# A change to a kernel

A Trainium2 kernel in raw Bass. Each change is traced through the code before it is run; then its result is given, and at the end why.

## The inputs

From the reference program:

~~~python
kernel_name = 'mk_gnn_preln_d1_gnn_r32_f0fe2a'
~~~

The reference program's inputs, by name, type and shape:

~~~text
x: float32 [50000, 160]
src: int32 [25000]
dst: int32 [25000]
edge_attr_32: float32 [25000, 32]
node_vec1: float32 [50000, 1]
L0_gnn_W1: float32 [64, 8, 64]
L0_gnn_W2: float32 [32, 8, 64]
L0_gnn_W3: float32 [64, 8, 32]
L0_gnn_W4: float32 [32, 8, 32]
L0_gnn_Wm: float32 [160, 160]
L0_gnn_bm: float32 [160]
L0_gnn_Wu: float32 [320, 160]
L0_gnn_bu: float32 [160]
~~~

## The kernel

This version passes the check below.

~~~python
import numpy as np
import concourse.bass as bass
from concourse import mybir
from contextlib import ExitStack
N_NODES, N_EDGES = 50000, 25000
D, DE = 160, 32
MUL0, MUL1, MB = 64, 32, 8
P = 128
EPS = 1e-5
RPP = 8
GROUP = P * RPP
NG = -(-N_NODES // GROUP)
TAIL_ROWS = N_NODES - (NG - 1) * GROUP
TAIL_P = TAIL_ROWS // RPP
TAIL_A = TAIL_P // 16 * 16
XS = 4
TPC = 4
CHUNK = TPC * P
NC = -(-N_EDGES // CHUNK)
E_PAD = NC * CHUNK
OUT_ROWS = N_NODES + P
C_S1 = 1.0 / np.sqrt(2.0) / np.sqrt(MUL0 * MB)
C_S2 = 1.0 / np.sqrt(2.0) / (np.sqrt(3.0) * np.sqrt(MUL1 * MB))
C_V1 = 1.0 / np.sqrt(2.0) / np.sqrt(MUL0 * MB)
C_V2 = 1.0 / np.sqrt(2.0) / np.sqrt(MUL1 * MB)
def gnn_program(nc, x, dst_cols, src_cols, src_rows, attr_t, w1, w2, w3, w4, wm_t, bm, wu_top,
                wu_bot, bu, eye, eye160, delta, earlier, spare, out):
    f32, i32 = mybir.dt.float32, mybir.dt.int32
    ALU, ACT = mybir.AluOpType, mybir.ActivationFunctionType
    ctx = ExitStack()
    def sb(name, shape, dt=f32):
        return ctx.enter_context(nc.sbuf_tensor(name, shape, dt))
    def sem(name):
        return ctx.enter_context(nc.semaphore(name))
    with ctx:
        bank = [ctx.enter_context(nc.psum_tensor(f"bank{i}", [P, 512], f32)) for i in range(8)]
        ident = sb("ident", [P, P])
        deltas = sb("deltas", [P, MUL1])
        before = sb("before", [P, P])
        spare_row = sb("spare_row", [P, 1])
        w1_raw, w1_sb = sb("w1_raw", [P, 4, MUL0]), sb("w1_sb", [P, 4, MUL0])
        w2_raw, w2_sb = sb("w2_raw", [P, 2, MUL0]), sb("w2_sb", [P, 2, MUL0])
        w3_raw, w3_sb = sb("w3_raw", [MUL0, 2, P]), sb("w3_sb", [MUL0, 2, P])
        w4_raw, w4_sb = sb("w4_raw", [P, 2, MUL1]), sb("w4_sb", [P, 2, MUL1])
        wmT_a, wmT_b = sb("wmT_a", [P, D + 1]), sb("wmT_b", [D - P, D + 1])
        wub_a, wub_b = sb("wub_a", [P, D]), sb("wub_b", [D - P, D])
        wc_s, wc_v = sb("wc_s", [P, D]), sb("wc_v", [3 * MUL1 + 1, D])
        wut_raw_a, wut_a = sb("wut_raw_a", [P, 2, D]), sb("wut_a", [P, 2, D])
        wut_raw_b, wut_b = sb("wut_raw_b", [P, D]), sb("wut_b", [P, D])
        eps_ap = sb("eps_ap", [P, 1])
        eye_a, eye_b = sb("eye_a", [P, 2, D]), sb("eye_b", [P, D])
        x_sb = sb("x_sb", [P, XS, RPP, D])
        y_sb = sb("y_sb", [P, 2, RPP, D])
        hn = sb("hn", [P, 2, RPP // 2, 384])
        hT_a, hT_b = sb("hT_a", [P, 2, 512]), sb("hT_b", [P, 2, 256])
        bst = sb("bst", [P, RPP, 6])
        mv = sb("mv", [P, RPP, 2])
        std = sb("std", [P, RPP])
        r0, r1, r2 = sb("r0", [P, RPP]), sb("r1", [P, RPP]), sb("r2", [P, RPP])
        rstd = sb("rstd", [P, 2, RPP])
        nbias = sb("nbias", [P, 2, RPP])
        dst_sb = sb("dst_sb", [P, 2, TPC], i32)
        src_sb = sb("src_sb", [P, 2, TPC], i32)
        src_f = sb("src_f", [P, TPC])
        src_row = sb("src_row", [P, 2, CHUNK], i32)
        attr = sb("attr", [P, 2, 8, CHUNK])
        xg = sb("xg", [P, 2, TPC, D])
        hg = sb("hg", [P, 2, TPC, 5, 4, 32])
        xsT = sb("xsT", [MUL0, CHUNK])
        xv2 = sb("xv2", [P, CHUNK])
        p_xs = sb("p_xs", [P, 2, 2, CHUNK])
        p_v2 = sb("p_v2", [P, 3, 2, CHUNK])
        p_d = sb("p_d", [P, 3, 2, CHUNK])
        p_y = sb("p_y", [P, 2, 3, CHUNK])
        equal = sb("equal", [P, 2, TPC, P])
        scrap = sb("scrap", [P, TPC, P])
        n_before = sb("n_before", [P, TPC])
        to_spare = sb("to_spare", [P, TPC])
        shift = sb("shift", [P, TPC])
        row_f = sb("row_f", [P, 2, TPC])
        row_i = sb("row_i", [P, 2, TPC], i32)
        tp_s = sb("tp_s", [P, CHUNK])
        tp_v = sb("tp_v", [3 * MUL1 + 1, CHUNK])
        raw_msg = sb("raw_msg", [P, TPC, D])
        msg = sb("msg", [P, 2, TPC, D])
        zero_rows = sb("zero_rows", [P, D])
        w_in = sem("w_in")
        w_ready = sem("w_ready")
        wc_mm = sem("wc_mm")
        x_in = [sem(f"x_in{s}") for s in range(XS)]
        y_out = [sem(f"y_out{s}") for s in range(2)]
        stats_done, mv_ready, std_ready = sem("stats_done"), sem("mv_ready"), sem("std_ready")
        rstd_step, norm_ready = sem("rstd_step"), sem("norm_ready")
        h_ready, hT_full, hT_ready, out_full, y_ready = (
            sem(n) for n in ("h_ready", "hT_full", "hT_ready", "out_full", "y_ready"))
        prep = sem("prep")
        dst_in = [sem(f"dst_in{s}") for s in range(2)]
        src_in = [sem(f"src_in{s}") for s in range(2)]
        attr_in = [sem(f"attr_in{s}") for s in range(2)]
        xg_in = [sem(f"xg_in{s}") for s in range(2)]
        g_stats, g_mv, g_std, g_step, g_norm, g_h = (
            sem(n) for n in ("g_stats", "g_mv", "g_std", "g_step", "g_norm", "g_h"))
        front_full, taken = sem("front_full"), sem("taken")
        s_full, v_full, raw_full, msg_full = (sem(n) for n in ("s_full", "v_full", "raw_full", "msg_full"))
        xsT_ready, xv2_ready, s_ready, v_ready, raw_ready, msg_ready = (
            sem(n) for n in ("xsT_ready", "xv2_ready", "s_ready", "v_ready", "raw_ready", "msg_ready"))
        pool_d1, pool_d = sem("pool_d1"), sem("pool_d")
        eq_ready, eq_step, row_ready = sem("eq_ready"), sem("eq_step"), sem("row_ready")
        spare_in = sem("spare_in")
        added = sem("added")
        msg_free = sem("msg_free")
        passed_dve, passed_pool = sem("passed_dve"), sem("passed_pool")
        N_W = 24
        block = ctx.enter_context(nc.Block())
        def bcast(ap, shape):
            return ap.broadcast_to(shape)
        def hg_block(s, t, n):
            return hg[:, s, t, n].rearrange("p b a -> p (b a)")
        def hg_scalars(s, t):
            return hg[:, s, t].rearrange("p n b a -> p (n b a)")[:, 96:96 + P]
        def rows_of(dram, g):
            return dram[bass.ds(g * GROUP, GROUP), :].rearrange("(p r) d -> p r d", r=RPP)
        TB = (NG - 1) * GROUP
        def tail_of(dram, p0, p1):
            return dram[TB + p0 * RPP:TB + p1 * RPP, :].rearrange("(p r) d -> p r d", r=RPP)
        @block.sync
        def _(sp):
            loads = [
                (ident[:], eye), (deltas[:], delta), (before[:], earlier), (spare_row[:], spare),
                (w1_raw[:], w1), (w2_raw[:], w2), (w3_raw[:], w3), (w4_raw[:], w4),
                (wmT_a[:, 0:D], wm_t[0:P, :]), (wmT_b[:, 0:D], wm_t[P:D, :]),
                (wmT_a[:, D:D + 1], bm[0:P, :]), (wmT_b[:, D:D + 1], bm[P:D, :]),
                (wub_a[:], wu_bot[0:P, :]), (wub_b[:], wu_bot[P:D, :]),
                (wut_raw_a[:, 0], wu_top[0:P, :]), (wut_raw_a[:, 1], wu_top[D - P:D, :]),
                (eye_a[:, 0], eye160[0:P, :]), (eye_a[:, 1], eye160[D - P:D, :]),
                (wut_raw_b[0:32, :], wu_top[P:D, :]), (wut_raw_b[32:33, :], bu),
                (wut_raw_b[64:65, :], bu), (wut_raw_b[96:P, :], wu_top[0:32, :]),
                (eye_b[0:32, :], eye160[P:D, :]), (eye_b[96:P, :], eye160[0:32, :]),
            ]
            assert len(loads) == N_W
            sp.wait_ge(prep, 1)
            sp.dma_start(x_sb[:, 0], rows_of(x, 0)).then_inc(x_in[0], 16)
            for dst, src in loads:
                sp.dma_start(dst, src).then_inc(w_in, 16)
            for g in range(1, XS):
                sp.dma_start(x_sb[:, g], rows_of(x, g)).then_inc(x_in[g], 16)
            def store(g, j):
                sp.wait_ge(y_ready, (g + 1) * 4)
                sp.dma_start(rows_of(out, g), y_sb[:, j % 2]).then_inc(y_out[j % 2], 16)
            def load(g, j):
                sp.dma_start(x_sb[:, j % XS], rows_of(x, g)).then_inc(x_in[j % XS], 16)
            with sp.Fori(0, (NG - 5) // XS) as q:
                for j in range(XS):
                    store(q * XS + j, j)
                    load(q * XS + j + XS, j)
            for g in range(NG - 5, NG - 1):
                store(g, g)
                if g + XS == NG - 1:
                    sp.dma_start(x_sb[0:TAIL_A, g % XS], tail_of(x, 0, TAIL_A)).then_inc(x_in[g % XS], 16)
                    sp.dma_start(x_sb[TAIL_A:TAIL_P, g % XS], tail_of(x, TAIL_A, TAIL_P)).then_inc(x_in[g % XS], 16)
            sp.wait_ge(y_ready, NG * 4)
            s = (NG - 1) % 2
            sp.dma_start(tail_of(out, 0, TAIL_A), y_sb[0:TAIL_A, s]).then_inc(y_out[s], 16)
            sp.dma_start(tail_of(out, TAIL_A, TAIL_P), y_sb[TAIL_A:TAIL_P, s]).then_inc(y_out[s], 16)
            def edge_load(c, j, gathered=None, reused=True, paced=True):
                s, z = j % 2, (j + 1) % 2
                if gathered is not None:
                    sp.wait_ge(xg_in[z], gathered)
                    sp.dma_start(dst_sb[:, z], dst_cols[c + 1]).then_inc(dst_in[z], 16)
                if reused:
                    sp.wait_ge(row_ready, c - 1)
                sp.dma_start(src_sb[:, s], src_cols[c]).then_inc(src_in[s], 16)
                sp.dma_start(src_row[:, s], src_rows[c].partition_broadcast(P)).then_inc(src_in[s], 16)
                if reused:
                    sp.wait_ge(taken, 6 * (c - 1))
                    sp.wait_ge(pool_d, c - 1)
                for b in range(4):
                    if paced and b:
                        sp.wait_ge(added, 64 * (c - 3) + 16 * b + 16)
                    sp.dma_start(attr[32 * b:32 * b + 32, s], attr_t[c, b].partition_broadcast(32)).then_inc(attr_in[s], 16)
            for c in range(2):
                sp.dma_start(dst_sb[:, c], dst_cols[c]).then_inc(dst_in[c], 16)
            edge_load(0, 0, reused=False, paced=False)
            edge_load(1, 1, 64, reused=False, paced=False)
            edge_load(2, 2, 64, paced=False)
            with sp.Fori(0, (NC - 5) // 2) as m:
                edge_load(2 * m + 3, 3, 64 * m + 128)
                edge_load(2 * m + 4, 4, 64 * m + 128)
            edge_load(NC - 2, NC - 2, 64 * (NC // 2))
            edge_load(NC - 1, NC - 1)
            sp.wait_ge(added, 16 * (1 + TPC * NC))
        @block.tensor
        def _(pe):
            pe.wait_ge(w_in, 16 * N_W)
            for rows, o, p0 in ((slice(0, MUL0), bank[4], 0), (slice(0, MUL0), bank[6], MUL0),
                                (slice(MUL0, D + 1), bank[5], 0)):
                p1 = p0 + rows.stop - rows.start
                nc.tensor.matmul(o[p0:p1, 0:D], wmT_a[:, rows], wub_a[:], start=True, stop=False)
                nc.tensor.matmul(o[p0:p1, 0:D], wmT_b[:, rows], wub_b[:], start=False, stop=True).then_inc(wc_mm, 1)
            pe.wait_ge(w_ready, 9)
            def transpose_half(n, s, half):
                pe.wait_ge(h_ready, n + 1)
                ta, tb = bank[half], bank[2 + half]
                for pair in range(2):
                    h2 = hn[:, s, 2 * half + pair]
                    nc.tensor.transpose(ta[:, 2 * pair * P:2 * pair * P + P], h2[:, 0:P], ident[:])
                    nc.tensor.transpose(ta[:, 2 * pair * P + P:2 * pair * P + 2 * P], h2[:, 2 * P:3 * P], ident[:])
                    last = nc.tensor.transpose(tb[:, pair * P:pair * P + P], h2[:, P:2 * P], ident[:])
                last.then_inc(hT_full, 1)
            def update_half(n, half, first=False):
                pe.wait_ge(hT_ready, n + 1)
                for t in range(2):
                    if not first:
                        pe.wait_ge(y_ready, 2 * n + t - 3)
                    o = bank[4 + 2 * half + t]
                    for pair in range(2):
                        tt, k0 = 2 * pair + t, 64 * t
                        nc.tensor.matmul(o[:, pair * D:pair * D + D], hT_a[:, half, tt * P:tt * P + P], wut_a[:, t],
                                         start=(pair == 0), stop=False, skip_group_check=True)
                        last = nc.tensor.matmul(
                            o[:, pair * D:pair * D + D], hT_b[k0:k0 + 64, half, pair * P:pair * P + P],
                            wut_b[k0:k0 + 64, :], start=False, stop=(pair == 1), skip_group_check=True)
                    last.then_inc(out_full, 1)
            def node_group(g, j):
                transpose_half(2 * g, j % 2, 0)
                update_half(2 * g - 1, 1)
                transpose_half(2 * g + 1, j % 2, 1)
                update_half(2 * g, 0)
            transpose_half(0, 0, 0)
            transpose_half(1, 0, 1)
            update_half(0, 0, first=True)
            transpose_half(2, 1, 0)
            update_half(1, 1, first=True)
            transpose_half(3, 1, 1)
            update_half(2, 0)
            with pe.Fori(0, (NG - 3) // 2) as q:
                node_group(2 * q + 2, 2)
                node_group(2 * q + 3, 3)
            node_group(NG - 1, NG - 1)
            update_half(2 * NG - 1, 1)
            pe.wait_ge(y_ready, 4 * NG)
            def front_x(s, pos, n):
                for t in range(TPC):
                    lhs = hg_scalars(s, t) if n is None else hg_block(s, t, n)
                    last = nc.tensor.transpose(bank[pos % 4][:, t * P:t * P + P], lhs, ident[:])
                last.then_inc(front_full, 1)
            def front_y(pos, j):
                nc.tensor.matmul(bank[pos % 4][:], w3_sb[:, j, :], xsT[:], start=True, stop=True).then_inc(front_full, 1)
            def scalars(w, n, p, first=False, last=False):
                for j in range(2):
                    mm = nc.tensor.matmul(bank[4][MUL0 * j:MUL0 * j + MUL0, :], w[:, n(j), :], p[:, j, :],
                                          start=first, stop=last)
                if last:
                    mm.then_inc(s_full, 1)
            def vectors(w, p, first=False, last=False):
                for i in range(3):
                    mm = nc.tensor.matmul(bank[5][MUL1 * i:MUL1 * i + MUL1, :], w, p(i), start=first, stop=last)
                return mm
            def messages(half):
                for u in range(2):
                    t = 2 * half + u
                    nc.tensor.matmul(bank[6][:, u * D:u * D + D], tp_s[:, t * P:t * P + P], wc_s[:],
                                     start=(u == 0), stop=False, skip_group_check=True)
                    mm = nc.tensor.matmul(bank[6][:, u * D:u * D + D], tp_v[:, t * P:t * P + P], wc_v[:],
                                          start=False, stop=(u == 1), skip_group_check=True)
                mm.then_inc(raw_full, 1)
            def merge(half, z):
                for u in range(2):
                    t = 2 * half + u
                    mm = nc.tensor.matmul(bank[7][:, u * D:u * D + D], equal[:, z, t, :], raw_msg[:, t, :],
                                          start=(u == 0), stop=(u == 1), skip_group_check=True)
                mm.then_inc(msg_full, 1)
            def edge_chunk(k, j, front=True, back=True):
                s, z = j % 2, (j + 1) % 2
                if front:
                    pe.wait_ge(g_h, k + 1)
                    if back:
                        pe.wait_ge(taken, 6 * k - 2)
                    front_x(s, 0, None)
                    if back:
                        pe.wait_ge(xv2_ready, k)
                        pe.wait_ge(taken, 6 * k - 1)
                    front_x(s, 1, 0)
                    front_x(s, 2, 1)
                if back:
                    pe.wait_ge(pool_d, k)
                    scalars(w2_sb, lambda j: j, p_d[:, 2], last=True)
                if front:
                    if back:
                        pe.wait_ge(taken, 6 * k)
                    front_x(s, 3, 2)
                if back:
                    pe.wait_ge(taken, 6 * k)
                    pe.wait_ge(v_ready, k)
                    vectors(deltas[:], lambda i: p_y[:, 0, i], first=True)
                    vectors(deltas[:], lambda i: p_y[:, 1, i])
                    vectors(w4_sb[:, 0, :], lambda i: p_v2[:, i, 0])
                    vectors(w4_sb[:, 1, :], lambda i: p_v2[:, i, 1], last=True).then_inc(v_full, 1)
                if front:
                    pe.wait_ge(taken, 6 * k + 1)
                    pe.wait_ge(s_ready, k + 1)
                    scalars(w1_sb, lambda j: j, p_xs[:, 0], first=True)
                    pe.wait_ge(xsT_ready, k + 1)
                    front_x(s, 4, 3)
                    pe.wait_ge(taken, 6 * k + 2)
                    scalars(w1_sb, lambda j: 2 + j, p_xs[:, 1])
                    front_x(s, 5, 4)
                if back:
                    pe.wait_ge(s_ready, k + 1)
                    pe.wait_ge(v_ready, k + 1)
                    pe.wait_ge(raw_ready, 2 * k)
                    messages(0)
                if front:
                    front_y(6, 0)
                    pe.wait_ge(taken, 6 * k + 3)
                    scalars(w2_sb, lambda j: j, p_d[:, 0])
                if back:
                    pe.wait_ge(eq_ready, k)
                    pe.wait_ge(raw_ready, 2 * k + 1)
                    pe.wait_ge(msg_ready, 2 * k)
                    merge(0, z)
                    messages(1)
                if front:
                    front_y(7, 1)
                    pe.wait_ge(taken, 6 * k + 4)
                    scalars(w2_sb, lambda j: j, p_d[:, 1])
                if back:
                    pe.wait_ge(raw_ready, 2 * k + 2)
                    pe.wait_ge(msg_ready, 2 * k + 1)
                    merge(1, z)
            edge_chunk(0, 0, back=False)
            with pe.Fori(0, (NC - 1) // 2) as m:
                edge_chunk(2 * m + 1, 1)
                edge_chunk(2 * m + 2, 2)
            edge_chunk(NC, NC, front=False)
        @block.scalar
        def _(act):
            act.wait_ge(w_in, 16 * N_W)
            nc.scalar.activation(w1_sb[:], w1_raw[:], ACT.Copy, scale=float(C_S1)).then_inc(w_ready, 1)
            nc.scalar.activation(w2_sb[:], w2_raw[:], ACT.Copy, scale=float(C_S2)).then_inc(w_ready, 1)
            nc.scalar.activation(w3_sb[:], w3_raw[:], ACT.Copy, scale=float(C_V1)).then_inc(w_ready, 1)
            nc.scalar.activation(w4_sb[:], w4_raw[:], ACT.Copy, scale=float(C_V2)).then_inc(w_ready, 1)
            act.wait_ge(wc_mm, 3)
            nc.scalar.activation(wc_s[0:MUL0], bank[4][0:MUL0, 0:D], ACT.Copy).then_inc(w_ready, 1)
            nc.scalar.activation(wc_s[MUL0:P], bank[6][MUL0:P, 0:D], ACT.Copy).then_inc(w_ready, 1)
            nc.scalar.activation(wc_v[:], bank[5][0:3 * MUL1 + 1, 0:D], ACT.Copy).then_inc(w_ready, 1)
            def node_sqrt(g):
                act.wait_ge(mv_ready, g + 1)
                nc.scalar.activation(std[:], mv[:, :, 1], ACT.Sqrt, bias=eps_ap[:]).then_inc(std_ready, 1)
            def node_norm(g, j, half):
                s = j % 2
                act.wait_ge(norm_ready, g + 1)
                for t in range(4 * half, 4 * half + 4):
                    at = 224 * (t % 2)
                    last = nc.scalar.activation(hn[:, s, t // 2, at:at + D], x_sb[:, j % XS, t], ACT.Relu,
                                                bias=nbias[:, s, t:t + 1], scale=rstd[:, s, t:t + 1])
                last.then_inc(h_ready, 1)
            def node_evac(n, half):
                act.wait_ge(hT_full, n + 1)
                nc.scalar.activation(hT_a[:, half], bank[half][:], ACT.Copy)
                nc.scalar.activation(hT_b[:, half], bank[2 + half][:, 0:256], ACT.Copy).then_inc(hT_ready, 1)
            def node_group(g, j, norm_next=True, sqrt_next=True):
                node_norm(g, j, 1)
                node_evac(2 * g, 0)
                if norm_next:
                    node_norm(g + 1, j + 1, 0)
                if sqrt_next:
                    node_sqrt(g + 2)
                node_evac(2 * g + 1, 1)
            act.wait_ge(prep, 2)
            node_sqrt(0)
            node_norm(0, 0, 0)
            node_sqrt(1)
            node_group(0, 0)
            with act.Fori(0, (NG - 5) // 4) as q:
                for j in range(1, 5):
                    node_group(4 * q + j, j)
            for g in range(NG - 4, NG):
                node_group(g, g, norm_next=g + 1 < NG, sqrt_next=g + 2 < NG)
            def edge_sqrt(c):
                act.wait_ge(g_mv, c + 1)
                nc.scalar.activation(std[:, 0:TPC], mv[:, 0:TPC, 1], ACT.Sqrt, bias=eps_ap[:]).then_inc(g_std, 1)
            def edge_norm(c, j, tiles, free=True):
                s = j % 2
                if tiles[0] == 0:
                    act.wait_ge(g_norm, c + 1)
                    if free:
                        act.wait_ge(front_full, 8 * c - 10)
                for t in tiles:
                    norm = dict(bias=nbias[:, s, t:t + 1], scale=rstd[:, s, t:t + 1])
                    sc = xg[:, s, t, 0:MUL0].rearrange("p (n a) -> p n a", n=2)
                    vc = xg[:, s, t, MUL0:D].rearrange("p (a i) -> p i a", i=3)
                    nc.scalar.activation(hg[:, s, t, 0:2], sc.unsqueeze(2).broadcast_to([P, 2, 4, 32]), ACT.Relu, **norm)
                    last = nc.scalar.activation(hg[:, s, t, 2:5], vc.unsqueeze(2).broadcast_to([P, 3, 4, 32]), ACT.Relu, **norm)
                if t == TPC - 1:
                    last.then_inc(g_h, 1)
            def raw_out(k, half):
                act.wait_ge(raw_full, 2 * k - 1 + half)
                nc.scalar.activation(raw_msg[:, 2 * half:2 * half + 2],
                                     bank[6][:, 0:2 * D].rearrange("p (t d) -> p t d", t=2),
                                     ACT.Copy).then_inc(raw_ready, 1)
            def msg_out(k, z, half):
                act.wait_ge(msg_full, 2 * k - 1 + half)
                if half == 0:
                    act.wait_ge(msg_free, k)
                    act.wait_ge(row_ready, k)
                    nc.scalar.activation(row_i[:, z], row_f[:, z], ACT.Copy)
                nc.scalar.activation(
                    msg[:, z, 2 * half:2 * half + 2], bank[7][:, 0:2 * D].rearrange("p (t d) -> p t d", t=2),
                    ACT.Copy).then_inc(msg_ready, 1)
            def edge_chunk(k, j, front=True, back=True, ahead=True):
                s, z = j % 2, (j + 1) % 2
                if front:
                    act.wait_ge(front_full, 8 * k + 1)
                    nc.scalar.activation(xsT[:], bank[0][0:MUL0, :], ACT.Copy).then_inc(xsT_ready, 1)
                if back:
                    act.wait_ge(s_full, k)
                    nc.scalar.activation(tp_s[:], bank[4][:], ACT.Copy).then_inc(s_ready, 1)
                if ahead:
                    edge_sqrt(k + 1)
                if back:
                    act.wait_ge(v_full, k)
                    nc.scalar.activation(tp_v[0:3 * MUL1], bank[5][0:3 * MUL1, :], ACT.Copy).then_inc(v_ready, 1)
                if ahead:
                    edge_norm(k + 1, j + 1, [0], free=back)
                if front:
                    act.wait_ge(front_full, 8 * k + 6)
                    if back:
                        act.wait_ge(pool_d, k)
                    nc.scalar.activation(xv2[:], bank[1][:], ACT.Copy).then_inc(xv2_ready, 1)
                if ahead:
                    edge_norm(k + 1, j + 1, [1], free=back)
                if back:
                    raw_out(k, 0)
                if ahead:
                    edge_norm(k + 1, j + 1, [2, 3], free=back)
                if back:
                    msg_out(k, z, 0)
                    raw_out(k, 1)
                    msg_out(k, z, 1)
            act.sem_inc(s_ready, 1)
            act.sem_inc(v_ready, 1)
            act.sem_inc(raw_ready, 2)
            act.sem_inc(msg_ready, 2)
            edge_sqrt(0)
            edge_norm(0, 0, range(TPC), free=False)
            edge_chunk(0, 0, back=False)
            with act.Fori(0, (NC - 3) // 2) as m:
                edge_chunk(2 * m + 1, 1)
                edge_chunk(2 * m + 2, 2)
            edge_chunk(NC - 2, NC - 2)
            edge_chunk(NC - 1, NC - 1, ahead=False)
            edge_chunk(NC, NC, front=False, ahead=False)
        @block.vector
        def _(dve):
            nc.vector.memset(wut_raw_b[:], 0.0)
            nc.vector.memset(eye_b[:], 0.0).then_inc(prep, 1)
            nc.vector.memset(eps_ap[:], EPS)
            nc.vector.memset(tp_v[3 * MUL1:3 * MUL1 + 1, :], 1.0)
            nc.vector.memset(zero_rows[:], 0.0)
            pads = hn[:, :, :, D:D + 64].rearrange("p s n (a b) -> p (s n) a b", a=2)
            nc.vector.memset(pads[:, :, :, 1:32], 0.0)
            nc.vector.memset(pads[:, :, :, 0:1], 1.0).then_inc(prep, 1)
            dve.wait_ge(w_in, 16 * N_W)
            nc.vector.tensor_tensor(wut_a[:], wut_raw_a[:], eye_a[:], ALU.add).then_inc(w_ready, 1)
            nc.vector.tensor_tensor(wut_b[:], wut_raw_b[:], eye_b[:], ALU.add).then_inc(w_ready, 1)
            def newton(var, mean, s, n, std_sem, value, step, step0, done):
                dve.wait_ge(std_sem, value)
                nc.vector.reciprocal(r0[:, 0:n], std[:, 0:n]).then_inc(step, 1)
                dve.wait_ge(step, step0 + 1)
                nc.vector.scalar_tensor_tensor(r1[:, 0:n], var, EPS, r0[:, 0:n], ALU.add, ALU.mult).then_inc(step, 1)
                dve.wait_ge(step, step0 + 2)
                nc.vector.scalar_tensor_tensor(r2[:, 0:n], r1[:, 0:n], -0.5, r0[:, 0:n], ALU.mult, ALU.mult).then_inc(step, 1)
                dve.wait_ge(step, step0 + 3)
                nc.vector.scalar_tensor_tensor(rstd[:, s, 0:n], r2[:, 0:n], 1.5, r0[:, 0:n], ALU.add, ALU.mult).then_inc(step, 1)
                dve.wait_ge(step, step0 + 4)
                nc.vector.scalar_tensor_tensor(nbias[:, s, 0:n], mean, -1.0, rstd[:, s, 0:n], ALU.mult, ALU.mult).then_inc(done, 1)
            def node_stats(g, j, arrived):
                s = j % 2
                dve.wait_ge(x_in[j % XS], arrived)
                for t in range(RPP):
                    last = nc.vector.bn_stats(bst[:, t], x_sb[:, j % XS, t])
                last.then_inc(stats_done, 1)
                dve.wait_ge(stats_done, g + 1)
                dve.sem_inc(passed_dve, 1)
                for t in range(RPP):
                    last = nc.vector.bn_aggr(mv[:, t], bst[:, t])
                last.then_inc(mv_ready, 1)
            def node_newton(g, j):
                newton(mv[:, :, 1], mv[:, :, 0], j % 2, RPP, std_ready, g + 1, rstd_step, 4 * g, norm_ready)
            def node_add(g, j, half, y_free=None):
                s = j % 2
                if y_free is not None and half == 0:
                    dve.wait_ge(y_out[s], y_free)
                for b in range(2 * half, 2 * half + 2):
                    dve.wait_ge(out_full, 4 * g + b + 1)
                    r0_, r1_ = 4 * (b // 2) + b % 2, 4 * (b // 2) + 4
                    nc.vector.tensor_tensor(
                        y_sb[:, s, r0_:r1_:2], bank[4 + b][:, 0:2 * D].rearrange("p (t d) -> p t d", t=2),
                        x_sb[:, j % XS, r0_:r1_:2], ALU.add).then_inc(y_ready, 1)
            def node_group(g, j, arrived=None, y_free=None):
                if arrived is not None:
                    node_stats(g + 2, j + 2, arrived)
                node_add(g, j, 0, y_free)
                if arrived is not None:
                    node_newton(g + 2, j + 2)
                node_add(g, j, 1)
            for g in range(2):
                node_stats(g, g, 16)
                node_newton(g, g)
            for g in range(2):
                node_group(g, g, 16)
            with dve.Fori(0, (NG - 5) // 4) as q:
                for j in range(2, 6):
                    node_group(4 * q + j, j, 16 * q + 16 * ((j + 2) // XS) + 16, 32 * q + 16 * (j // 2))
            for g in range(NG - 3, NG):
                last = g + 2 == NG - 1
                node_group(g, g, 16 * ((g + 2) // XS + 1) + 16 if last else None, 16 * (g // 2))
            def edge_stats(c, j, arrived):
                dve.wait_ge(xg_in[j % 2], arrived)
                for t in range(TPC):
                    last = nc.vector.bn_stats(bst[:, t], xg[:, j % 2, t])
                last.then_inc(g_stats, 1)
                dve.wait_ge(g_stats, c + 1)
                dve.sem_inc(passed_dve, 1)
                for t in range(TPC):
                    last = nc.vector.bn_aggr(mv[:, t], bst[:, t])
                last.then_inc(g_mv, 1)
            def edge_newton(c, j):
                newton(mv[:, 0:TPC, 1], mv[:, 0:TPC, 0], j % 2, TPC, g_std, c + 1, g_step, 4 * c, g_norm)
            def times(o, pos, a):
                n = a.shape[1]
                return nc.vector.tensor_tensor(o, bank[pos % 4][:].unsqueeze(1).broadcast_to([P, n, CHUNK]), a, ALU.mult)
            def rows(k, s, arrived):
                dve.wait_ge(src_in[s], 2 * arrived)
                nc.vector.tensor_copy(src_f[:], src_sb[:, s]).then_inc(eq_step, 1)
                dve.wait_ge(eq_step, 4 * k + 1)
                for t in range(TPC):
                    nc.vector.scalar_tensor_tensor(
                        scrap[:, t], src_row[:, s, t * P:t * P + P], src_f[:, t:t + 1], before[:],
                        ALU.is_equal, ALU.mult, accum_out=n_before[:, t:t + 1])
                    last = nc.vector.tensor_scalar(equal[:, s, t], src_row[:, s, t * P:t * P + P], src_f[:, t:t + 1],
                                                   None, ALU.is_equal)
                last.then_inc(eq_ready, 1)
                nc.vector.tensor_scalar(to_spare[:], src_f[:], -1.0, spare_row[:], ALU.mult, ALU.add).then_inc(eq_step, 1)
                dve.wait_ge(eq_ready, k + 1)
                dve.wait_ge(eq_step, 4 * k + 2)
                nc.vector.scalar_tensor_tensor(shift[:], n_before[:], 0.5, to_spare[:], ALU.is_gt, ALU.mult).then_inc(eq_step, 2)
                dve.wait_ge(eq_step, 4 * k + 4)
                nc.vector.tensor_tensor(row_f[:, s], shift[:], src_f[:], ALU.add).then_inc(row_ready, 1)
            def edge_chunk(k, j, arrived, arrived2, prev=True, ahead=True):
                s = j % 2
                dve.wait_ge(attr_in[s], 4 * arrived)
                for h in range(2):
                    dve.wait_ge(front_full, 8 * k + 2 + h)
                    times(p_xs[:, h], 1 + h, attr[:, s, 0:2]).then_inc(taken, 1)
                if ahead:
                    edge_stats(k + 1, j + 1, arrived2)
                for i in range(2):
                    dve.wait_ge(front_full, 8 * k + 4 + i)
                    times(p_d[:, i], 3 + i, attr[:, s, 2 + 2 * i:4 + 2 * i])
                    if ahead and i == 0:
                        edge_newton(k + 1, j + 1)
                    if prev and i == 0:
                        dve.wait_ge(v_full, k)
                    times(p_v2[:, i], 3 + i, attr[:, s, 0:2]).then_inc(taken, 1)
                rows(k, s, arrived)
                for u in range(2):
                    dve.wait_ge(front_full, 8 * k + 7 + u)
                    times(p_y[:, u], 6 + u, attr[:, s, 2 + u:8:2]).then_inc(taken, 1)
            edge_stats(0, 0, 64)
            edge_newton(0, 0)
            edge_chunk(0, 0, 16, 64, prev=False)
            with dve.Fori(0, (NC - 3) // 2) as m:
                edge_chunk(2 * m + 1, 1, 16 * m + 16, 64 * m + 128)
                edge_chunk(2 * m + 2, 2, 16 * m + 32, 64 * m + 128)
            n = NC // 2
            edge_chunk(NC - 2, NC - 2, 16 * n, 64 * n + 64)
            edge_chunk(NC - 1, NC - 1, 16 * n + 16, 0, ahead=False)
        @block.gpsimd
        def _(pool):
            pool.wait_ge(prep, 2)
            pool.sem_inc(msg_free, 3)
            pool.dma_start(out[N_NODES:OUT_ROWS, :], zero_rows[:]).then_inc(added, 16)
            def gather(s, t):
                nc.gpsimd.indirect_dma_start(
                    out=xg[:, s, t], out_offset=None, in_=x,
                    in_offset=bass.IndirectOffsetOnAxis(ap=dst_sb[:, s, t:t + 1], axis=0)).then_inc(xg_in[s], 16)
            def scatter(k2, s, t):
                if t == 0:
                    pool.wait_ge(msg_ready, 2 * k2 + 3)
                if t == 2:
                    pool.wait_ge(msg_ready, 2 * k2 + 4)
                pool.wait_ge(added, 64 * k2 + 16 * t + 16)
                pool.sem_inc(passed_pool, 1)
                nc.gpsimd.indirect_dma_start(
                    out=out, out_offset=bass.IndirectOffsetOnAxis(ap=row_i[:, s, t:t + 1], axis=0),
                    in_=msg[:, s, t], in_offset=None, compute_op=ALU.add).then_inc(added, 16)
            def product(o, s, n, done):
                nc.gpsimd.tensor_tensor(o, xv2[:].unsqueeze(1).broadcast_to([P, 2, CHUNK]),
                                        attr[:, s, n:n + 2], ALU.mult).then_inc(done, 1)
            def edge_chunk(k, j, arrived, arrived_attr, gathers=True, products=True, scatters=True):
                s = j % 2
                first = isinstance(k, int) and k == 0
                if scatters:
                    scatter(k - 2, s, 0)
                if gathers:
                    pool.wait_ge(dst_in[s], arrived)
                    pool.wait_ge(g_h, k + 1)
                    pool.sem_inc(passed_pool, 1)
                    gather(s, 0)
                    gather(s, 1)
                if scatters:
                    scatter(k - 2, s, 1)
                if gathers:
                    gather(s, 2)
                    gather(s, 3)
                if scatters:
                    scatter(k - 2, s, 2)
                if products:
                    pool.wait_ge(attr_in[s], arrived_attr)
                    pool.wait_ge(xv2_ready, k + 1)
                    product(p_d[:, 2], s, 6, pool_d1)
                if scatters:
                    scatter(k - 2, s, 3)
                    pool.wait_ge(added, 64 * k - 48)
                    pool.sem_inc(msg_free, 1)
                if products:
                    if not first:
                        pool.wait_ge(v_full, k)
                    product(p_v2[:, 2], s, 0, pool_d)
            for s in range(2):
                pool.wait_ge(dst_in[s], 16)
                pool.sem_inc(passed_pool, 1)
                for t in range(TPC):
                    gather(s, t)
            edge_chunk(0, 0, 32, 64, scatters=False)
            edge_chunk(1, 1, 32, 64, scatters=False)
            pool.wait_ge(y_out[0], 16 * ((NG + 1) // 2) + 16)
            pool.wait_ge(y_out[1], 16 * (NG // 2))
            with pool.Fori(0, (NC - 5) // 2) as m:
                edge_chunk(2 * m + 2, 2, 16 * m + 48, 64 * m + 128)
                edge_chunk(2 * m + 3, 3, 16 * m + 48, 64 * m + 128)
            edge_chunk(NC - 3, NC - 3, 16 * (NC // 2) + 16, 64 * (NC // 2))
            edge_chunk(NC - 2, NC - 2, 0, 64 * (NC // 2), gathers=False)
            edge_chunk(NC - 1, NC - 1, 0, 64 * (NC // 2) + 64, gathers=False)
            edge_chunk(NC, NC, 0, 0, gathers=False, products=False)
            edge_chunk(NC + 1, NC + 1, 0, 0, gathers=False, products=False)
def kernel(**inputs):
    import numpy as _np
    import concourse.bacc as _bacc
    from concourse import mybir as _mybir
    from concourse.bass_utils import run_bass_kernel_spmd as _run
    get = lambda n: _np.ascontiguousarray(inputs[n])
    pad = E_PAD - N_EDGES
    dst = _np.concatenate([get("dst"), _np.zeros(pad, _np.int32)])
    src = _np.concatenate([get("src"), (N_NODES + _np.arange(N_EDGES, E_PAD) % P).astype(_np.int32)])
    attr = _np.concatenate([get("edge_attr_32"), _np.zeros((pad, DE), _np.float32)])
    order = _np.array([[MB * kind and (MB + 3 * b + kind - 1) or b for kind in range(4) for b in (4 * 0 + b4, 4 + b4)]
                       for b4 in range(4)])
    attr_t = attr[:, order.ravel()].reshape(NC, CHUNK, 4, 8).transpose(0, 2, 3, 1)
    hid = _np.concatenate([_np.arange(MUL0)] + [MUL0 + i + 3 * _np.arange(MUL1) for i in range(3)])
    w1, w2, w3, w4 = (get(f"L0_gnn_W{i}") for i in (1, 2, 3, 4))
    wm, wu = get("L0_gnn_Wm"), get("L0_gnn_Wu")
    eye = _np.eye(D, dtype=_np.float32)
    arrays = {
        "x": get("x"),
        "dst_cols": dst.reshape(NC, TPC, P).transpose(0, 2, 1),
        "src_cols": src.reshape(NC, TPC, P).transpose(0, 2, 1),
        "src_rows": src.reshape(NC, CHUNK),
        "attr_t": attr_t,
        "w1": w1.reshape(2, 32, 2, 4, MUL0).transpose(3, 1, 0, 2, 4).reshape(P, 4, MUL0),
        "w2": w2.reshape(32, 2, 4, MUL0).transpose(2, 0, 1, 3).reshape(P, 2, MUL0),
        "w3": w3.reshape(MUL0, 2, P),
        "w4": w4.reshape(32, 2, 4, MUL1).transpose(2, 0, 1, 3).reshape(P, 2, MUL1),
        "wm_t": wm[hid].T,
        "bm": get("L0_gnn_bm").reshape(D, 1),
        "wu_top": wu[:D], "wu_bot": wu[D:], "bu": get("L0_gnn_bu").reshape(1, D),
        "eye": eye[:P, :P], "eye160": eye,
        "delta": _np.tile(eye[:MUL1, :MUL1], (4, 1)),
        "earlier": _np.tril(_np.ones((P, P), _np.float32), -1),
        "spare": (N_NODES + _np.arange(P, dtype=_np.float32)).reshape(P, 1),
    }
    nc = _bacc.Bacc("TRN2", target_bir_lowering=False, num_devices=1)
    args = {}
    for name, a in arrays.items():
        arrays[name] = a = _np.ascontiguousarray(a)
        args[name] = nc.dram_tensor(name, a.shape, _mybir.dt.from_np(a.dtype), kind="ExternalInput").ap()
    out = nc.dram_tensor("out", (OUT_ROWS, D), _mybir.dt.float32, kind="ExternalOutput").ap()
    gnn_program(nc, *args.values(), out)
    got = _run(nc, [arrays], core_ids=[0]).results[0]["out"]
    return got[:N_NODES]
~~~

## The check

Each version is built for the chip and then run in the instruction-level simulator with its race detector on. The run must end, and the outputs must be finite and agree with the reference within bounds. A version can fail by a data race, a semaphore race, a deadlock, NaN or inf, wrong values, a read of memory that it has not written, or a refusal by the build. The simulator fills memory that was never written with NaN and refuses most reads of bytes that still belong to an earlier tile. The race detector takes semaphore waits and drains, with what follows from them, as order. Queue order serves between TensorE's matmuls and transposes, except in the row-tile case below; on another engine it does not order a compute instruction's write after an earlier compute instruction's read, whatever the distance. It also counts as data races, when nothing orders them, two engines on one PSUM bank and 32-partition quadrant, reads included; two matmuls from different row tiles of one tiling mode into one bank and quadrant; and two Pool instructions in which different Q7 cores both read or both write the same 16 partitions, the cores being counted from each operand's start partition. A wait on an engine's compute instruction covers its earlier compute instructions. Most reads of SBUF or PSUM bytes last written under another tensor's name are refused, padding included.

## Change 1, to the kernel above

~~~diff
--- before.py
+++ after.py
@@ -283,7 +283,7 @@
                     front_x(s, 1, 0)
                     front_x(s, 2, 1)
                 if back:
-                    pe.wait_ge(pool_d, k)
+                    pe.wait_ge(pool_d1, k)
                     scalars(w2_sb, lambda j: j, p_d[:, 2], last=True)
                 if front:
                     if back:
@@ -291,6 +291,7 @@
                     front_x(s, 3, 2)
                 if back:
                     pe.wait_ge(taken, 6 * k)
+                    pe.wait_ge(pool_d, k)
                     pe.wait_ge(v_ready, k)
                     vectors(deltas[:], lambda i: p_y[:, 0, i], first=True)
                     vectors(deltas[:], lambda i: p_y[:, 1, i])
@@ -580,7 +581,7 @@
         @block.gpsimd
         def _(pool):
             pool.wait_ge(prep, 2)
-            pool.sem_inc(msg_free, 3)
+            pool.sem_inc(msg_free, 2)
             pool.dma_start(out[N_NODES:OUT_ROWS, :], zero_rows[:]).then_inc(added, 16)
             def gather(s, t):
                 nc.gpsimd.indirect_dma_start(
@@ -623,12 +624,13 @@
                     product(p_d[:, 2], s, 6, pool_d1)
                 if scatters:
                     scatter(k - 2, s, 3)
-                    pool.wait_ge(added, 64 * k - 48)
-                    pool.sem_inc(msg_free, 1)
                 if products:
                     if not first:
                         pool.wait_ge(v_full, k)
                     product(p_v2[:, 2], s, 0, pool_d)
+                if scatters:
+                    pool.wait_ge(added, 64 * k - 48)
+                    pool.sem_inc(msg_free, 1)
             for s in range(2):
                 pool.wait_ge(dst_in[s], 16)
                 pool.sem_inc(passed_pool, 1)
~~~

### Trace

1. The diff, hunk by hunk.
   - PE back part: the wait before `scalars(w2_sb, ..., p_d[:, 2], last=True)` moves from `pool_d` to `pool_d1` (bank 4).
   - PE: `pe.wait_ge(pool_d, k)` is added before `vectors` (bank 5, `p_y`, `p_v2`).
   - Pool: the starting value of `msg_free` goes from 3 to 2.
   - Pool: the wait on `added` and the `msg_free` increment move behind the `p_v2[:, 2]` product.

2. Does `pool_d1 >= k` cover the data? Pool chunk k-1 issues `product(p_d[:, 2], s, 6, pool_d1)`, one engine-attached increment per chunk, so value k means chunk k-1's product has completed. Trip k=1 needs 1, from Pool chunk 0; the last, k=NC=49, needs 49, from Pool chunk 48. Both exist.

3. Could Pool overwrite `p_d[:, 2]` before PE reads it? Pool chunk k waits `xv2_ready >= k+1`. ACT raises that after `front_full >= 8k+6`, which PE signals on `front_x(s, 5, 4)`, later than the scalar matmuls. TensorE matmuls complete in program order, so the overwrite is held back.

4. `p_v2[:, 2]` is read only in `vectors`, now behind `pool_d >= k`. Its next write waits `v_full >= k`, signalled by the last vector matmul. `front_x(s, 3, 2)` may now run before `pool_d`; it writes bank 3, whose last reader is counted by `taken >= 6k`, and reads `hg`, covered by `g_h`.

5. Other users of `pool_d`: SP reloads an `attr` slot after `pool_d >= c-1`, and ACT rewrites `xv2` after `pool_d >= k`. The increment still sits on the chunk's second product, and a wait on it covers the first. Both reads of `attr` and `xv2` stay protected.

6. `pool_d` no longer implies that scatters have landed. Who used that? `msg_out(k)` writes chunk k-1 into slot (k-1)%2, last read by the scatters of chunk k-3. In the old code value 3 let `msg_out(3)` through, and protection came through `pool_d` → merge → `msg_full`. That path is gone, so the new count must serve.

7. Count `msg_free`. Pool chunks 2, 3, ... each add 1, so after chunk q it is 2+(q-1)=q+1. `msg_out(1)` and `msg_out(2)` pass at 2, both on fresh slots. `msg_out(3)` needs 3, given after Pool chunk 2 passes `added >= 80`: 16 for zeros plus 64 for chunk 0. A middle trip, k=20, needs Pool chunk 19, which waits `added >= 1168 = 16+64*18`, hence chunks 0 to 17; chunk 17 is exactly the slot's previous user. The last, k=49, needs chunk 48 and chunk 46's scatters. `row_i` is written after the same wait.

8. Does the higher threshold close a cycle? `msg_out(k)` waits for the end of Pool chunk k-1. That chunk needs `msg_ready` up to 2(k-3)+4 = 2k-2, reached by `msg_out(k-2)` with the initial 2; `xv2_ready >= k`, raised in ACT chunk k-1; `v_full >= k-1`, from PE chunk k-1; and `g_h >= k`. All precede the blocked ACT instruction. SP's `attr` load for chunk k-1 asks at most `added >= 64(k-4)+64`, supplied by Pool chunk k-2. No cycle appears.

9. Is `added` ambiguous with the wait moved? Each scatter waits for the total of all earlier ones, and no DMA on `added` is issued between scatter 3 and the moved wait. Only one is in flight, so 64k-48 means all landed. SP paces on `added` with thresholds on the same single chain, without needing `pool_d`.

10. `sem_inc(msg_free)` runs on the sequencer and does not prove the preceding product complete, but ACT takes from it only the scatter completion established by the `added` wait. For chunks NC and NC+1, with no products, the order is unchanged. The first two chunks skip both lines.

11. The product now overlaps scatter 3 in flight. It reads `xv2` and `attr` and writes `p_v2`, disjoint from `msg` and `row_i`. Both products start at partition 0, so each core keeps its own partitions. `row_f[:, s]` reuse is held by `g_std`, since ACT's next square root follows `msg_out`; that is untouched.

12. The riskiest access is ACT overwriting `msg` and `row_i` while a scatter reads them. The start of 2 with `act.wait_ge(msg_free, k)` closes it at the exact count. Nothing found fails, and the forecast is a pass.

Verdict before the run: it passes the check (chance of passing: 94 in 100).

### Result

The version passed the check.

## Why change 1 passed

A near version failed with a data race:

~~~text
RaceCondition: Single-core race (core 0)
WRITE(row_i) without proper synchronization with prior op READ(row_i) that updates added to 80, but this WRITE only waited on added >= 64.
Prior Instruction I-2270 :  PL DMACopy out=[dt.float32@out_set:[[160, 50128], [1, 160]]] in=[dt.float32@msg_set+480:[[1280, 128], [1, 160]], dt.int32@row_i_set+3:[[8, 128], [1, 1]], R[Pool_last_index_2268]] queue=qPoolDynamic mode=Copy oob_is_err=True cce_op=AluOpType.add single_packet=False ant_dge_precooked=False  update:S[added]+=16
[cut]
~~~

From that version to this one:

~~~diff
--- before.py
+++ after.py
@@ -582,5 +582,5 @@
         def _(pool):
             pool.wait_ge(prep, 2)
-            pool.sem_inc(msg_free, 3)
+            pool.sem_inc(msg_free, 2)
             pool.dma_start(out[N_NODES:OUT_ROWS, :], zero_rows[:]).then_inc(added, 16)
             def gather(s, t):
~~~

The weak place is slot reuse in `msg_out`: `msg_out(3)` rewrites `row_i[:, 0]` and `msg[:, 0]`, last read by chunk 0's scatters. Before the change, `pool.wait_ge(added, 64 * k - 48)` stood ahead of the product that raises `pool_d`. So `pool_d >= 3` implied `added >= 80`, and PE carried that to ACT through `msg_full`; the starting `msg_free` of 3 did no harm.

The change puts that wait behind the product. `pool_d >= 3` now implies only the wait inside chunk 0's scatter 3, `added >= 64`. The order must come from `act.wait_ge(msg_free, k)`. Starting at 2, the third count exists only after Pool chunk 2 has passed `added >= 80` (16 for the zero rows, 64 for four scatters).

The near version differs only in starting at 3, so `msg_out(3)` passes one increment early. Its message fits: the read updates `added` to 80, uses `msg_set+480` and `row_i_set+3` (slot 0, t = 3), and the write "only waited on added >= 64". The message does not print the writing instruction; it is likely the `row_i` copy in `msg_out(3)`. The deciding rule comes from the code's counts and the message, and the Trainium skill's page on DMA agrees: only the full completion increment shows that a DMA has finished.

On a chip. No chip run of this version is shown, and a pass in the simulator leaves that open.

The trace in hindsight. The forecast was right, and steps 6 and 7 decided it: they found the lost `pool_d` path and counted `msg_free` exactly (3 after Pool chunk 2; `added >= 1168` for k=20). The message's 80 and 64 match these counts.

One part is too wide. Step 11: "`row_f[:, s]` reuse is held by `g_std`" fails for the last `rows(48)`. `ahead=False` leaves out the newton there, and the last one waits for `g_std` 49, raised in ACT chunk 47 before `msg_out(47)`. `pe.wait_ge(msg_ready, 2 * k + 1)` before `merge(1, z)` in PE chunk 47 holds it: 95 comes from half 0 of `msg_out(47)`, after the `row_i` copy, and precedes every `front_full` value of chunk 48 that DVE waits for (386 and up). `pe.wait_ge(s_ready, k + 1)` holds it too: 49 comes from ACT chunk 48, after `msg_out(47)`, and precedes the `front_full` value of 389. The verdict stands.

The pass settles step 8's cycle and step 9's count for the simulator.

To carry over. When a wait moves behind an instruction whose semaphore also carried that wait's order to other engines, find every reuse that relied on it and recount the starting value of the semaphore that must now carry it.
